# A change to a kernel

A Trainium2 kernel in Tile. Each change is traced through the code before it is run; then its result is given, and at the end why.

## The inputs

The reference program's inputs, by name, type and shape:

~~~text
x: float32 [6250, 256]
src: int32 [100000]
dst: int32 [100000]
edge_type_8: int32 [100000]
L0_gnn_W1: float32 [256, 128]
L0_gnn_b1: float32 [128]
L0_gnn_W2: float32 [128, 256]
L0_gnn_b2: float32 [256]
L0_ffn_router_w: float32 [8, 256]
L0_ffn_w1: float32 [8, 256, 256]
L0_ffn_b1: float32 [8, 256]
L0_ffn_w2: float32 [8, 256, 256]
L0_ffn_b2: float32 [8, 256]
L1_gnn_W: float32 [8, 256, 256]
L1_gnn_attn_src: float32 [8, 32]
L1_gnn_attn_dst: float32 [8, 32]
L1_ffn_Wr: float32 [256, 8]
L1_ffn_br: float32 [8]
L1_ffn_W1: float32 [8, 256, 512]
L1_ffn_b1: float32 [8, 512]
L1_ffn_W2: float32 [8, 512, 256]
L1_ffn_b2: float32 [8, 256]
L1_ffn_gamma: float32 [256]
L1_ffn_beta: float32 [256]
~~~

## The kernel

This version passes the check below. Parts that the changes do not touch are left out, as marked.

~~~python
from contextlib import ExitStack
import concourse.bass as bass
import concourse.tile as tile
from concourse import mybir
from concourse.masks import make_identity
from concourse._compat import with_exitstack
F32 = mybir.dt.float32
FR = mybir.dt.float32r
BF16 = mybir.dt.bfloat16
I32 = mybir.dt.int32
AF = mybir.ActivationFunctionType
ALU = mybir.AluOpType
AX = mybir.AxisListType
ET = mybir.EngineType
PSUM = bass.MemoryType.PSUM
DRAM = bass.MemoryType.DRAM
P = 128
N = 6250
NT = 49
NP = NT * P
D = 256
HID = 128
E = 100000
NB = 784
JB, PB = 7, 112
RECROWS = (NB + 1) * P
R = 8
H = 8
HD = 32
NX = 8
FF = 512
HW = D + H
BIG = 2.0 ** 100
CAP = 977.0
W = 80
GB = 4
NG = NB // GB
NW = NP + W
BB = 16
NBAT = NB // BB
PS = 119
NS = JB * PS
SK = NS // NT
CG = 2
FG = 4
# ... lines 46 to 52 stand in the diff
                        m_wr, m_br, m_w1, m_b1, m_w2, m_b2, m_gamma, m_beta, out):
    nc = tc.nc
    def bcast_row(ap, width):
        return bass.AP(tensor=ap.tensor, offset=ap.offset, ap=[[0, P], [1, width]])
    def gather(dst, table, idx):
        nc.gpsimd.indirect_dma_start(out=dst, out_offset=None, in_=table,
                                     in_offset=bass.IndirectOffsetOnAxis(ap=idx, axis=0))
    def registers(row, engines, high):
        _, vals = nc.values_load_multi_w_load_instructions(
            row, engines=engines, min_val=0, max_val=high,
            skip_runtime_bounds_check_because="clamped where they are computed")
        return vals
    dram = ctx.enter_context(tc.tile_pool(name="dram", bufs=1, space=DRAM))
    rec2 = dram.tile([RECROWS, 4], I32, name="rec2")
    blocks_tab = dram.tile([NB, P * 4], I32, name="blocks_tab")
    xb_tab = dram.tile([NP, D], F32, name="xb_tab")
    g1_tab = dram.tile([NP, HID], F32, name="g1_tab")
    g2_tab = dram.tile([NP, 3 * HID], BF16, name="g2_tab")
    x2_tab = dram.tile([NP, D], F32, name="x2_tab")
    h_tab = dram.tile([NP * R, HW], F32, name="h_tab")
    sdst_tab = dram.tile([NW, 3, R * H], BF16, name="sdst_tab")
    typ_tab = dram.tile([P, NB], F32, name="typ_tab")
    si_tab = dram.tile([P, NB], I32, name="si_tab")
    dloc_tab = dram.tile([P, NB], F32, name="dloc_tab")
    neg_tab = dram.tile([PB, JB * (2 * P + 2)], BF16, name="neg_tab")
    sd_tab = dram.tile([P, NB * H], F32, name="sd_tab")
    const = ctx.enter_context(tc.tile_pool(name="const", bufs=1))
    small = ctx.enter_context(tc.tile_pool(name="small", bufs=2))
    ident = const.tile([P, P], F32, name="ident")
    make_identity(nc, ident)
    identb = const.tile([P, P], BF16, name="identb")
    nc.vector.tensor_copy(identb, ident)
    prow_i = const.tile([P, 1], I32, name="prow_i")
    nc.gpsimd.iota(prow_i, pattern=[[0, 1]], base=0, channel_multiplier=1)
    pcol = const.tile([P, 1], F32, name="pcol")
    nc.vector.tensor_copy(pcol, prow_i)
    colf = const.tile([P, P], F32, name="colf")
    nc.gpsimd.iota(colf.bitcast(I32), pattern=[[1, P]], base=0, channel_multiplier=0)
    nc.vector.tensor_copy(colf, colf.bitcast(I32))
    ones = const.tile([P, P], F32, name="ones")
    nc.vector.memset(ones, 1.0)
    exp_i = const.tile([P, NX], F32, name="exp_i")
    nc.vector.tensor_scalar(exp_i, colf[:, :NX], -float(NX), None, op0=ALU.add)
    col8 = const.tile([P, P, 8], BF16, name="col8")
    nc.vector.tensor_copy(col8, colf[:, :, None].to_broadcast([P, P, 8]))
    base_f = const.tile([P, NG], F32, name="base_f")
    dinv = const.tile([P, NT], F32, name="dinv")
    rounds_i = const.tile([1, 1], I32, name="rounds_i")
    roff0 = const.tile([P, 1], F32, name="roff0")
    one_round = const.tile([P, 1], F32, name="one_round")
    base_i = const.tile([1, NG], I32, name="base_i")
    basef = const.tile([1, NG], F32, name="basef")
    roff = const.tile([P, 1], F32, name="roff")
    def rsqrt_steps(dst, src, eps, n):
        v = small.tile([P, n], F32, name="rs_v", tag=f"rs_v{n}")
        nc.vector.tensor_scalar(v, src, eps, None, op0=ALU.add)
        yield
        s = small.tile([P, n], F32, name="rs_s", tag=f"rs_s{n}")
        y = small.tile([P, n], F32, name="rs_y", tag=f"rs_y{n}")
        nc.vector.tensor_scalar(y.bitcast(I32), v.bitcast(I32), 1, None, op0=ALU.logical_shift_right)
        yield
        nc.vector.tensor_scalar(y.bitcast(I32), y.bitcast(I32), -1.0, float(0x5F3759DF), op0=ALU.mult, op1=ALU.add)
        yield
        for i in range(3):
            nc.vector.tensor_mul(s, y, y)
            yield
            nc.vector.scalar_tensor_tensor(s, s, -0.5, v, op0=ALU.mult, op1=ALU.mult)
            yield
            nc.vector.scalar_tensor_tensor(dst if i == 2 else y, s, 1.5, y, op0=ALU.add, op1=ALU.mult)
            yield
    def rsqrt(dst, src, eps, n):
        for _ in rsqrt_steps(dst, src, eps, n):
            pass
    def layernorm(dsts, tiles):
        n = len(tiles)
        mv = small.tile([P, n, 2], F32, name="ln_mv", tag=f"ln_mv{n}")
        for i, t in enumerate(tiles):
            st = small.tile([P, 6], F32, name="ln_st", bufs=4)
            nc.vector.bn_stats(st, t)
            nc.vector.bn_aggr(mv[:, i, :], st)
# ... lines 133 to 203 left out
                same = ep2.tile([P, P], F32, name="same")
# ... lines 205 to 215 left out
                at = ep2.tile([P, 1], F32, name="at")
# ... lines 217 to 322 left out
        ph = psAB.tile([P, FG, HID], F32, name="ph", tag="ph", bufs=2)
# ... lines 324 to 358 left out
    def conv_groups(groups, wp, pp):
        for g0 in range(groups.start, groups.stop, 16):
            gg = range(g0, min(g0 + 16, groups.stop))
# ... lines 362 to 510 left out
    with tc.tile_pool(name="stage", bufs=2, side="right") as sg:
# ... lines 512 to 522 left out
        mid = sg.tile([3 * NX, 2], F32, name="mid", bufs=1)
        nc.vector.tensor_scalar(mid[:, 0:1], pcol[:3 * NX], float(NX), None, op0=ALU.is_ge)
        nc.vector.tensor_scalar(mid[:, 1:2], pcol[:3 * NX], float(2 * NX), None, op0=ALU.is_lt)
        nc.vector.tensor_mul(mid[:, 0:1], mid[:, 0:1], mid[:, 1:2])
        b2l = sg.tile([3 * NX, D], F32, name="b2l", bufs=1)
        nc.vector.tensor_sub(b2l, b2s, b2h.bitcast(F32))
        nc.vector.tensor_scalar(b2l, b2l, mid[:, 0:1], None, op0=ALU.mult)
        nc.vector.tensor_scalar(mid[:, 1:2], mid[:, 0:1], -1.0, 1.0, op0=ALU.mult, op1=ALU.add)
        nc.vector.scalar_tensor_tensor(e_b2, b2h.bitcast(F32), mid[:, 1:2], b2l, op0=ALU.mult, op1=ALU.add)
# ... lines 532 to 582 left out
    psAB.release()
    def softmax8(wp, dst, src, n):
        m = wp.tile([P, n], F32, name="sm_m", tag=f"sm_m{n}")
        nc.vector.tensor_reduce(m, src, axis=AX.X, op=ALU.max)
        nc.vector.tensor_tensor(dst, src, m[:, :, None].to_broadcast([P, n, NX]), ALU.subtract)
        nc.scalar.activation(dst, dst, AF.Exp)
        nc.vector.tensor_reduce(m, dst, axis=AX.X, op=ALU.add)
        nc.vector.reciprocal(m, m)
        nc.vector.tensor_tensor(dst, dst, m[:, :, None].to_broadcast([P, n, NX]), ALU.mult)
    def top1(wp, src, n, which):
        best = wp.tile([P, n], F32, name="best", tag=f"best{which}_{n}")
        nc.vector.tensor_reduce(best, src, axis=AX.X, op=ALU.max)
        hot = wp.tile([P, n, NX], F32, name="hot", tag=f"hot{which}_{n}")
        nc.vector.tensor_tensor(hot, src, best[:, :, None].to_broadcast([P, n, NX]), ALU.is_equal)
        ex = exp_i[:, None, :].to_broadcast([P, n, NX])
        nc.vector.tensor_tensor(hot, hot, ex, ALU.mult)
        place_ = wp.tile([P, n], F32, name="place_", tag=f"place{which}_{n}")
        nc.vector.tensor_reduce(place_, hot, axis=AX.X, op=ALU.min)
        nc.vector.tensor_tensor(hot, ex, place_[:, :, None].to_broadcast([P, n, NX]), ALU.is_equal)
        return best, hot, place_
    def top2(wp, pr, n):
        b1_, h1_, p1_ = top1(wp, pr, n, 1)
        rest = wp.tile([P, n, NX], F32, name="rest", tag=f"rest{n}")
        nc.vector.scalar_tensor_tensor(rest, h1_, -2.0, pr, op0=ALU.mult, op1=ALU.add)
        b2_, h2_, p2_ = top1(wp, rest, n, 2)
        return (b1_, h1_, p1_), (b2_, h2_, p2_)
    BUFS = {"moe": 2, "rel": 1}
    with tc.tile_pool(name="wC", bufs=2) as wp, tc.tile_pool(name="psC", bufs=1, space=PSUM) as pp:
        for t0 in range(NP, NW, W):
            zpad = wp.tile([W, 3, R * H], BF16, name="zpad", bufs=1)
            nc.vector.memset(zpad, 0.0)
            nc.sync.dma_start(sdst_tab[t0:t0 + W, :, :], zpad)
        state = {"next": 0, "after": []}
        gelu_on = wp.tile([1, 1], F32, name="gelu_on", bufs=1)
        nc.vector.memset(gelu_on, 0.0)
        def idle(steps):
            for _ in range(steps):
                yield
        def one_hot(s):
            oh = wp.tile([P, P, 8], BF16, name="oh", tag="oh", bufs=2)
            nc.vector.tensor_tensor(oh, col8, dst_s[:, None, s:s + 8].to_broadcast([P, P, 8]), ALU.is_equal)
            return oh
        def slots(hi):
            for s in range(state["next"], hi):
                state["next"] = s + 1
                if s % 16 == 0:
                    m = min(16, NS + 7 - s)
                    state["regs"] = registers(off_s[0:1, s:s + m], (ET.DVE,), NP - P)
                if s % 8 == 0:
                    state["now"] = state["oh"] if s else one_hot(0)
                if s % 8 == 4 and s + 4 < NS:
                    state["oh"] = one_hot(s + 4)
                if s % 4 == 0:
                    state["msg"] = wp.tile([P, 4, 3, HID], BF16, name="msg2", tag="msg2", bufs=3)
                msg = state["msg"]
                gather(msg[:, s % 4].rearrange("p s f -> p (s f)"), g2_tab[:, :], src_s[:, s:s + 1])
                pc = pp.tile([P, P], F32, name="pc", tag="pc", bufs=3)
                for i in range(3):
                    nc.tensor.matmul(pc, msg[:, s % 4, i, :], state["now"][:, :, s % 8], start=(i == 0), stop=(i == 2))
                add_up(0)
                state["after"].append((state["regs"][s % 16], pc))
                yield
        def add_up(left):
            while len(state["after"]) > left:
                at, pc = state["after"].pop(0)
                av = acc[:, bass.ds(at, P)]
                nc.vector.tensor_tensor(av, av, pc, ALU.add)
        def features(tiles, n, nm, out_, both=None):
            z = wp.tile([P, CG, D], F32, name="z", tag="nat", bufs=2)
            mv = small.tile([P, n, 2], F32, name="ln_mv", tag=f"ln_mv{n}")
            for i, t in enumerate(tiles):
                st = small.tile([P, 6], F32, name="ln_st", bufs=4)
                nc.vector.bn_stats(st, t)
                nc.vector.bn_aggr(mv[:, i, :], st)
                yield
            rstd = small.tile([P, n], F32, name="ln_rstd", tag=f"ln_rstd{n}")
            off = small.tile([P, n], F32, name="ln_off", tag=f"ln_off{n}")
            yield from rsqrt_steps(rstd, mv[:, :, 1], 1e-5, n)
            nc.vector.scalar_tensor_tensor(off, mv[:, :, 0], -1.0, rstd, op0=ALU.mult, op1=ALU.mult)
            yield
# ... lines 663 to 668 stand in the diff
                for i, t in enumerate(tiles):
                    nc.scalar.activation(both[i], t, AF.Identity, bias=off[:, i:i + 1], scale=rstd[:, i:i + 1])
                    yield
            zt = [wp.tile([P, 2, CG * P], FR, name=f"zt{s}", tag=f"{nm}{s}", bufs=BUFS[nm]) for s in range(2)]
            pz = pp.tile([P, 2, CG * P], F32, name="pz", tag="pz", bufs=1)
            for k in range(2):
                for i in range(n):
                    nc.tensor.transpose(pz[:, k, i * P:(i + 1) * P], z[:, i, k * P:(k + 1) * P], ident)
                yield
            M = n * P
            for k in range(2):
                nc.scalar.activation(zt[0][:, k, :M], pz[:, k, :M], AF.Copy)
                yield
            yield from idle(1)
            for k in range(2):
                nc.vector.tensor_tensor(zt[1][:, k, :M], pz[:, k, :M], zt[0][:, k, :M].bitcast(F32), ALU.subtract)
                yield
            out_[nm] = zt
        def cols(ts2, k, a, b):
            return [t[:, k, a:b] for t in ts2]
        def begin(c):
            k0, n = c["k0"], c["n"]
            c["num"] = registers(perm[0:1, 0, k0:k0 + n], (ET.DVE,), NT - 1)
            c["node"] = registers(perm[0:1, 1, k0:k0 + n], (ET.DVE, ET.Activation, ET.SP), NP - P)
            c["row"] = registers(perm[0:1, 2, k0:k0 + n], (ET.SP,), (NP - P) * R)
            x1 = c["x1"] = wp.tile([P, CG, D], F32, name="x1", tag="x1", bufs=2)
            for i in range(n):
                nc.sync.dma_start(x1[:, i, :], xb_tab[bass.ds(c["node"][i], P), :])
        def chosen_before(c):
            k0, n = c["k0"], c["n"]
            add_up(0)
            if "x1" not in c:
                begin(c)
            num, node, x1 = c["num"], c["node"], c["x1"]
            ag = [wp.tile([P, CG, P], FR, name=f"ag{s}", tag=f"ag{s}", bufs=1) for s in range(2)]
            for i in range(n):
                split(ag[0][:, i, :], ag[1][:, i, :], acc[:, bass.ds(node[i], P)])
                yield
            yield from idle(3)
            for i in range(n):
                py = pp.tile([P, D], F32, name="py", tag="pz", bufs=1)
                product(py, [a[:, i, :] for a in ag], w2)
                yield
                nc.vector.scalar_tensor_tensor(x1[:, i, :], py, dinv[:, bass.ds(num[i], 1)], x1[:, i, :],
                                               op0=ALU.mult, op1=ALU.add)
                yield
            xo = c["xo"] = wp.tile([P, CG, D], F32, name="xo", tag="xo", bufs=3)
            yield from features([x1[:, i, :] for i in range(n)], n, "moe", c, [xo[:, i, :] for i in range(n)])
            zt = c["moe"]
            yield from idle(1)
            pl = pp.tile([P, CG, NX], F32, name="pl", tag="pz", bufs=1)
            for i in range(n):
                for k in range(2):
                    product(pl[:, i, :], cols(zt, k, i * P, (i + 1) * P), [w[:, k, :] for w in rwt], k == 0, k == 1)
            yield
            lg = c["lg"] = wp.tile([P, n, NX], F32, name="lg", tag=f"lg{n}")
            nc.vector.tensor_copy(lg, pl[:, :n, :])
            yield
        def largest(src, n, which):
            best = wp.tile([P, n], F32, name="best", tag=f"best{which}_{n}")
            nc.vector.tensor_reduce(best, src, axis=AX.X, op=ALU.max)
            yield
            hot = wp.tile([P, n, NX], F32, name="hot", tag=f"hot{which}_{n}")
            nc.vector.tensor_tensor(hot, src, best[:, :, None].to_broadcast([P, n, NX]), ALU.is_equal)
            yield
            ex = exp_i[:, None, :].to_broadcast([P, n, NX])
            nc.vector.tensor_tensor(hot, hot, ex, ALU.mult)
            yield
            place_ = wp.tile([P, n], F32, name="place_", tag=f"place{which}_{n}")
            nc.vector.tensor_reduce(place_, hot, axis=AX.X, op=ALU.min)
            yield
            nc.vector.tensor_tensor(hot, ex, place_[:, :, None].to_broadcast([P, n, NX]), ALU.is_equal)
            yield
            return best, hot
        def chosen_after(c):
            if c is not groups[-1]:
                begin(groups[c["i"] + 1])
            n, lg, xo = c["n"], c["lg"], c["xo"]
            pr = wp.tile([P, n, NX], F32, name="pr", tag=f"pr{n}")
            m = wp.tile([P, n], F32, name="sm_m", tag=f"sm_m{n}")
            nc.vector.tensor_reduce(m, lg, axis=AX.X, op=ALU.max)
            yield
            nc.vector.tensor_tensor(pr, lg, m[:, :, None].to_broadcast([P, n, NX]), ALU.subtract)
            yield
            nc.scalar.activation(pr, pr, AF.Exp)
            nc.scalar.activation(gelu_on, gelu_on, AF.Gelu)
            yield from idle(5)
            nc.vector.tensor_reduce(m, pr, axis=AX.X, op=ALU.add)
            yield
            nc.vector.reciprocal(m, m)
            yield
            nc.vector.tensor_tensor(pr, pr, m[:, :, None].to_broadcast([P, n, NX]), ALU.mult)
            yield
            v1, h1 = yield from largest(pr, n, 1)
            nc.vector.scalar_tensor_tensor(pr, h1, -2.0, pr, op0=ALU.mult, op1=ALU.add)
            yield
            v2, h2 = yield from largest(pr, n, 2)
            den = wp.tile([P, n], F32, name="den", tag=f"den{n}")
            nc.vector.tensor_add(den, v1, v2)
            yield
            nc.vector.tensor_scalar(den, den, 1e-12, None, op0=ALU.max)
            yield
            nc.vector.reciprocal(den, den)
            yield
            nc.vector.tensor_mul(v1, v1, den)
            nc.vector.tensor_mul(v2, v2, den)
            yield
            cw = c["cw"] = wp.tile([P, n, NX], F32, name="cw", tag=f"cw{n}")
            nc.vector.tensor_tensor(cw, h1, v1[:, :, None].to_broadcast([P, n, NX]), ALU.mult)
            nc.vector.tensor_tensor(h2, h2, v2[:, :, None].to_broadcast([P, n, NX]), ALU.mult)
            yield
            nc.vector.tensor_add(cw, cw, h2)
            yield
            cw3 = wp.tile([P, n, 3, NX], FR, name="cw3", tag=f"cw3{n}")
            nc.vector.tensor_copy(cw3[:, :, 0:2, :], cw[:, :, None, :].to_broadcast([P, n, 2, NX]))
            yield
            nc.vector.tensor_tensor(cw3[:, :, 2, :], cw, cw3[:, :, 0, :].bitcast(F32), ALU.subtract)
            yield
            yield from idle(2)
            pct = pp.tile([3 * NX, CG * P], F32, name="pct", tag="py", bufs=2)
            for i in range(n):
                nc.tensor.transpose(pct[:, i * P:(i + 1) * P], cw3[:, i].bitcast(F32).rearrange("p s e -> p (s e)"), ident)
            yield
# ... lines 792 to 798 stand in the diff
            yield
            nc.vector.tensor_add(xo[:, :n], xo[:, :n], pb[:, :n])
            yield
        def experts(c):
            n, M, xo, zt, cw = c["n"], c["n"] * P, c["xo"], c["moe"], c["cw"]
            late = []
            def step():
                for w in late:
                    w[0] -= 1
                while late and late[0][0] <= 0:
                    late.pop(0)[1]()
            def first(e, f, g):
                ph = pp.tile([P, CG * P], F32, name="ph", tag="ph", bufs=2)
                for k in range(2):
                    product(ph[:, :M], [w[:, e, k, f * P:(f + 1) * P] for w in e_w1], cols(zt, k, 0, M), k == 0, k == 1)
                gf = wp.tile([P, CG * P], F32, name="gf", tag="gf", bufs=2)
                nc.scalar.activation(gf[:, :M], ph[:, :M], AF.Gelu, bias=e_b1[:, e, f:f + 1])
                nc.scalar.activation(g[0][:, f, :M], gf[:, :M], AF.Copy)
                late.append([2, lambda: nc.vector.tensor_tensor(g[1][:, f, :M], gf[:, :M], g[0][:, f, :M].bitcast(F32),
                                                                ALU.subtract)])
            def second(e, i, g):
                py = pp.tile([P, D], F32, name="py2", tag="py", bufs=2)
                for f in range(2):
                    product(py, cols(g, f, i * P, (i + 1) * P), [w[:, e, f, :] for w in e_w2], f == 0, f == 1)
                late.append([1, lambda: nc.vector.scalar_tensor_tensor(
                    xo[:, i, :], py, cw[:, i, e:e + 1], xo[:, i, :], op0=ALU.mult, op1=ALU.add)])
            before = None
            for e in range(NX + 1):
                g = None
                if e < NX:
                    g = [wp.tile([P, 2, CG * P], FR, name=f"g{s}", tag=f"g{s}") for s in range(2)]
                    for f in range(2):
                        step()
                        first(e, f, g)
                        yield 6 * max(M, P) / 2.4
                if before:
                    for i in range(n):
                        step()
                        second(e - 1, i, before)
                        yield 6 * D / 2.4
                before = g
            step()
            assert not late
            c["done"] = True
        def normed(c):
            assert c["done"]
            xo = [c["xo"][:, i, :] for i in range(c["n"])]
            for i in range(c["n"]):
                nc.sync.dma_start(x2_tab[bass.ds(c["node"][i], P), :], xo[i])
            yield from features(xo, c["n"], "rel", c)
        def relations(c):
            node, row, zt = c["node"], c["row"], c["rel"]
            for i in range(c["n"]):
                zi = [cols(zt, k, i * P, (i + 1) * P) for k in range(2)]
                ps_ = pp.tile([P, 2, R, H], F32, name="ps_", tag="py", bufs=2)
                for k in range(2):
                    product(ps_.rearrange("p s r h -> p (s r h)"), zi[k], cols(wt, k, R * D, NA), k == 0, k == 1)
                yield 6 * P / 2.4
                sc = wp.tile([P, 2, R, H], F32, name="sc", tag="sc", bufs=2)
                so = wp.tile([P, 3, R * H], BF16, name="so", tag="so")
                pd = sc[:, 1].rearrange("p r h -> p (r h)")
                hv = h_tab[bass.ds(row[i], P * R), :].rearrange("(p r) f -> p r f", r=R)
                before = None
                def keep(q, ph):
                    ho = wp.tile([P, 2, HW], F32, name="ho", tag="ho", bufs=3)
                    if q == 0:
                        nc.vector.tensor_copy(sc, ps_)
                    nc.scalar.activation(ho[:, :, :D], ph, AF.Copy)
                    nc.vector.tensor_copy(ho[:, :, D:], sc[:, 0, 2 * q:2 * q + 2, :])
                    nc.sync.dma_start(hv[:, 2 * q:2 * q + 2, :], ho)
                    if q == 1:
                        nc.vector.tensor_copy(so[:, 0, :], pd)
                        nc.vector.tensor_tensor(pd, pd, so[:, 0, :], ALU.subtract)
                    if q == 2:
                        nc.vector.tensor_copy(so[:, 1, :], pd)
                        nc.vector.tensor_tensor(so[:, 2, :], pd, so[:, 1, :], ALU.subtract)
                        nc.sync.dma_start(sdst_tab[bass.ds(node[i], P), :, :], so)
                for q in range(4):
                    ph = pp.tile([P, 2, D], F32, name="phr", tag="ph", bufs=2)
                    for k in range(2):
                        product(ph.rearrange("p r f -> p (r f)"), zi[k], cols(wt, k, q * 512, (q + 1) * 512), k == 0, k == 1)
                        if k == 1:
                            keep(q, ph)
                        yield 3 * 512 / 2.4
        def interleave(parts):
            (main, total), sides = parts[0], [list(s) + [0] for s in parts[1:]]
            at = 0.0
            for cost in main:
                at += cost
                for s in sides:
                    steps, number, lo, hi, done = s
                    due = number * min(max((at / total - lo) / (hi - lo), 0.0), 1.0)
                    while s[4] < due and s[0] is not None:
                        if next(s[0], s) is s:
                            s[0] = None
                        s[4] += 1
            for s in sides:
                if s[0] is not None:
                    for _ in s[0]:
                        pass
        def chain(*gens):
            for g in gens:
                yield from g
        sizes = [1]
        while sum(sizes) < NT - 1:
            sizes.append(min(CG, NT - 1 - sum(sizes)))
        sizes.append(1)
        groups = [dict(i=i, k0=sum(sizes[:i]), n=n) for i, n in enumerate(sizes)]
        ng = len(groups)
        def group_slots(i):
            return slots(SK * (groups[i]["k0"] + groups[i]["n"])) if i < ng else iter(())
        def exp_cost(n):
            return NX * 2 * 6 * n * P / 2.4 + NX * n * 6 * D / 2.4
        def rel_cost(n):
            return n * (6 * P + 4 * 6 * 512) / 2.4
        with tc.manual_schedule(engines={ET.PE, ET.DVE, ET.Activation}):
            for _ in group_slots(0):
                pass
            for i in range(ng + 2):
                ce = groups[i - 1] if 1 <= i <= ng else None
                cr = groups[i - 2] if i >= 2 else None
                ta, tb = exp_cost(ce["n"]) if ce else 0.0, rel_cost(cr["n"]) if cr else 0.0
                nsl = SK * groups[i + 1]["n"] if i + 1 < ng else 0
                if i == 0:
                    def timed():
                        for _ in group_slots(1):
                            yield 1.0
                    interleave([(timed(), float(nsl)), (chosen_before(groups[0]), NCB, 0.0, 0.5),
                                (chosen_after(groups[0]), NCA, 0.5, 1.0)])
                    continue
                def main():
                    if ce:
                        yield from experts(ce)
                    if cr:
                        yield from relations(cr)
                half = ta / (ta + tb)
                sides = []
                if i < ng:
                    mid = half + 0.06 if ce and cr else 0.5
                    sides.append((chosen_before(groups[i]), NCB, 0.0, mid - 0.01))
                    sides.append((chosen_after(groups[i]), NCA, mid, 1.0))
                sides.append((group_slots(i + 1), nsl, 0.0, 1.0))
                if ce:
                    sides.append((normed(ce), NNO, half + 0.01, 1.02))
                interleave([(main(), ta + tb)] + sides)
    wts.release()
    slot_pool.release()
    acc_pool.release()
    acc_pool = tc.alloc_tile_pool(name="acc3_pool", bufs=1)
    acc = acc_pool.tile([P, 3, NW], F32, name="acc3")
    nc.any.memset(acc, 0.0)
    with tc.tile_pool(name="att1", bufs=1) as fp, \
            tc.tile_pool(name="att", bufs=2) as wp, \
            tc.tile_pool(name="att_ps", bufs=1, space=PSUM) as pp:
        typf = fp.tile([P, NB], F32, name="typf2")
        si_i = fp.tile([P, NB], I32, name="si_i2")
        dloc = fp.tile([P, NB], F32, name="dloc2")
        negf = fp.tile([PB, JB, 2 * P + 2], BF16, name="negf2")
        nc.sync.dma_start(negf.rearrange("p j c -> p (j c)"), neg_tab[:, :])
        for v, tab in ((typf, typ_tab), (si_i, si_tab), (dloc, dloc_tab)):
            nc.sync.dma_start(v, tab[:, :])
        sel = fp.tile([H, 3, P], F32, name="sel")
        for j, (per, base) in enumerate(((HD, 0), (HD, P), (1, 0))):
            si = fp.tile([H, P], I32, name="si", tag="si", bufs=2)
            nc.gpsimd.iota(si, pattern=[[1, P]], base=base, channel_multiplier=-per)
            nc.vector.tensor_scalar(sel[:, j], si, 0.0, None, op0=ALU.is_ge)
            nc.vector.scalar_tensor_tensor(sel[:, j], si, float(per), sel[:, j], op0=ALU.is_lt, op1=ALU.mult)
        of_head = fp.tile([P, H], F32, name="of_head")
        hi_ = fp.tile([P, H], I32, name="hi_")
        nc.gpsimd.iota(hi_, pattern=[[-1, H]], base=H, channel_multiplier=1)
        nc.vector.tensor_scalar(hi_, hi_, H - 1, None, op0=ALU.bitwise_and)
        nc.vector.tensor_scalar(of_head, hi_, 0.0, None, op0=ALU.is_equal)
        of_block = fp.tile([P, BB], F32, name="of_block")
        bi_ = fp.tile([P, BB], I32, name="bi_")
        nc.gpsimd.iota(bi_, pattern=[[-H, BB]], base=0, channel_multiplier=1)
        nc.vector.tensor_scalar(of_block, bi_, 0.0, None, op0=ALU.is_ge)
        nc.vector.scalar_tensor_tensor(of_block, bi_, float(H), of_block, op0=ALU.is_lt, op1=ALU.mult)
        block_rows = fp.tile([PB, PB * H], BF16, name="block_rows")
        nc.vector.tensor_copy(block_rows.rearrange("p (b h) -> p b h", h=H),
                              ident[:PB, :PB, None].to_broadcast([PB, PB, H]))
        wide = [fp.tile([W, 3 * P], F32, name=f"wide{i}") for i in range(3)]
        for w_ in wide:
            nc.vector.memset(w_, 0.0)
        rel = fp.tile([P, R], F32, name="rel")
        nc.vector.scalar_tensor_tensor(rel, colf[:, :R], 1.0, one_round[:, 0:1].to_broadcast([P, R]),
                                       op0=ALU.add, op1=ALU.mult)
        nc.vector.tensor_scalar(rel, rel, -1.0, None, op0=ALU.add)
        last_round = fp.tile([P, 1], F32, name="last_round")
        def one_hot(g):
            oh = wp.tile([P, GB, W], F32, name="oh", tag="oh", bufs=OHS)
            nc.vector.tensor_tensor(oh, colf[:, None, :W].to_broadcast([P, GB, W]),
                                    dloc[:, g * GB:(g + 1) * GB, None].to_broadcast([P, GB, W]), ALU.is_equal)
            return oh
        def target_scores(oh, win, psd):
            pt = pp.tile([W, GB, P], F32, name="pt", tag="pt")
            for b in range(GB):
                nc.tensor.transpose(pt[:, b, :], oh[:, b, :], ident)
            ot = wp.tile([W, GB, P], BF16, name="ot", tag="ot")
            nc.scalar.activation(ot, pt, AF.Copy)
            for b in range(GB):
                for i in range(3):
                    nc.tensor.matmul(psd[:, b, :], ot[:, b, :], win[:, i, :], start=(i == 0), stop=(i == 2))
        def of_relation(dst, psd, mask, n):
            sdm = wp.tile([P, 2 * GB, R, H], F32, name="sdm", tag="sdm")
            nc.vector.tensor_tensor(sdm[:, :n], psd.rearrange("p b (r h) -> p b r h", r=R),
                                    mask[:, :, :, None].to_broadcast([P, n, R, H]), ALU.mult)
            nc.vector.tensor_reduce(dst, sdm[:, :n].rearrange("p b r h -> p b h r"), axis=AX.X, op=ALU.add)
        zs = fp.tile([P, BB * H], F32, name="zs")
        nc.vector.memset(zs, 0.0)
        nc.sync.dma_start(sd_tab.rearrange("p (k c) -> p k c", c=BB * H),
                          zs[:, None, :].to_broadcast([P, NBAT, BB * H]))
        with tc.If(n_rounds > 1):
            first_round(dloc)
            with tc.For_i(0, n_rounds, 1):
                next_round(dloc)
                for g in range(NG):
                    (b_sp,) = registers(base_i[0:1, g:g + 1], (ET.SP,), NP)
                    win = wp.tile([W, 3, R * H], BF16, name="win", tag="win", bufs=8)
                    nc.sync.dma_start(win, sdst_tab[bass.ds(b_sp, W), :, :])
                    psd = pp.tile([P, 2 * GB, R * H], F32, name="psd", tag="psd")
                    target_scores(one_hot(g), win, psd[:, :GB, :])
                    allm = wp.tile([P, GB, R], F32, name="allm", tag="mask")
                    nc.vector.tensor_tensor(allm, typf[:, g * GB:(g + 1) * GB, None].to_broadcast([P, GB, R]),
                                            colf[:, None, :R].to_broadcast([P, GB, R]), ALU.is_equal)
# ... lines 1023 to 1112 left out
                self.ph = pp.tile([H, 2, BB], F32, name="ph", tag="pchain")
# ... lines 1114 to 1233 left out
        def all_batches():
            nc.vector.memset(carry, -BIG)
            table, before = [], None
            for k in range(NBAT):
                before = Batch(k, before)
                for at, part in before.parts():
                    table.append((k * PERIOD + at, len(table), part))
# ... lines 1241 to 1404 left out
                    ph = pp.tile([P, CG * P], F32, name="ph", tag="ph")
# ... lines 1406 to 1415 left out
                py = pp.tile([P, D], F32, name="py", tag="py")
# ... lines 1417 to 1428 left out
def kernel(**inputs):
    import numpy as np
    import concourse.bacc as bacc
    from concourse.bass_utils import run_bass_kernel_spmd
# ... lines 1433 to 1460 left out
    for name, a in arrays.items():
        a = np.ascontiguousarray(a)
        fed[f"in_{name}"] = a
        args.append(nc.dram_tensor(f"in_{name}", a.shape, mybir.dt.from_np(a.dtype), kind="ExternalInput").ap())
    args.append(nc.dram_tensor("out_0", (N, D), F32, kind="ExternalOutput").ap())
# ... lines 1466 to 1469 left out
~~~

## The check

Each version is built for the chip and then run in the instruction-level simulator with its race detector on. The run must end, and the outputs must be finite and agree with the reference within bounds. A version can fail by a data race, a semaphore race, a deadlock, NaN or inf, wrong values, a read of memory that it has not written, or a refusal by the build. The simulator fills memory that was never written with NaN and refuses most reads of bytes that still belong to an earlier tile. Tile gives a tile its slot at its first write; tiles of one tag take their slots in the order in which the code first writes them, while other ready work may be reordered; a deadlock over slots is found when the kernel is built.

## Change 1, to the kernel above

~~~diff
--- before.py
+++ after.py
@@ -46,7 +46,7 @@
 ROWS = 12
 OHS = 14
 INTO = 13.2
-NCB, NCA, NNO = 40, 37, 23
+NCB, NCA, NNO = 52, 48, 32
 @with_exitstack
 def kernel_body(ctx: ExitStack, tc: tile.TileContext, x, rec, g_w1, g_b1, g_w2, g_b2,
                         rw_t, f_w1, f_b1, f_w2, f_b2, a_w, a_wt, a_att,
@@ -663,6 +663,7 @@
             for i, t in enumerate(tiles):
                 nc.scalar.activation(z[:, i, :], t, AF.Identity, bias=off[:, i:i + 1], scale=rstd[:, i:i + 1])
                 yield
+            yield from idle(1)
             if both:
                 nc.vector.tensor_scalar(rstd, rstd, 1.0, None, op0=ALU.add)
                 yield
@@ -792,7 +793,7 @@
             cwt = wp.tile([3 * NX, CG * P], FR, name="cwt", tag="cwt", bufs=1)
             nc.vector.tensor_copy(cwt[:, :n * P], pct[:, :n * P])
             yield
-            yield from idle(1)
+            yield from idle(2)
             pb = pp.tile([P, CG, D], F32, name="pb", tag="py", bufs=2)
             for i in range(n):
                 nc.tensor.matmul(pb[:, i, :], cwt[:, i * P:(i + 1) * P], e_b2, start=True, stop=True)
~~~

### Trace

1. Hunks in order.
   - `NCB, NCA, NNO = 52, 48, 32` (was 40, 37, 23) alters how fast `interleave` advances `chosen_before`, `chosen_after` and `normed`.
   - `yield from idle(1)` in `features` adds one empty step between the `z` activations and what follows.
   - `idle(2)` in `chosen_after` adds one empty step before the `pb` matmuls.
   - No shape, tag or operand is altered. What moves is the traced order of instructions on PE, DVE and Activation, which `tc.manual_schedule(engines={ET.PE, ET.DVE, ET.Activation})` covers.

2. Counts for n=2.
   - `chosen_before`: 2 split, 3 idle, 4 for `py`, 28 in `features`, then idle, `pl` and `lg`: 40 yields.
   - `chosen_after`: 37 yields with the new idle.
   - `features` inside `normed`: bn 1-2, rsqrt 3-14, `off` 15, `z` 16-17, idle 18, transposes 19-20, `zt[0]` 21-22, idle 23, `zt[1]` 24-25.
   - Numbers above the true counts only make a side finish early, since `next(s[0], s) is s` ends it.

3. Could `chosen_after` start before `c["lg"]` exists? `chosen_before` has `hi = mid - 0.01`. There `due` is 52, above 40, so it has ended, and `chosen_after` starts only past `mid`. Closed. The idle steps emit nothing, so they add no operand.

4. Could `normed` meet `assert c["done"]` too early? The last expert yield leaves at/total equal to `half`, and `lo` is `half + 0.01`. The next pull of `main` runs `c["done"] = True` before any relation cost is added. Closed. At i=1, `half` is 1, so `normed` runs only in the final drain.

5. Where does `normed(ce)` write `zt`? The tile line has `tag=f"{nm}{s}", bufs=BUFS[nm]`, and `BUFS = {"moe": 2, "rel": 1}`. The new "rel0" therefore needs the single slot that `relations(cr)` still reads through `zi`, up to its last product, i=n-1, q=3, k=1. The question is how many products are traced after the `zt[0]` write.

6. Trip i=2: ce has n=2 and cr has n=1.
   - ta = 20480, tb = 5440, total 25920, half 0.7901, lo 0.8001, width 0.2199.
   - Step 21 needs a fraction above 20/32 = 0.625, so `at` above about 24300. The relation yields are 20800, then every 640: q2k0 at 24000, q2k1 at 24640. The write follows q2k1, after `keep(2, ph)` is traced.
   - q3 takes q1's "ph" slot, whose reader `keep(1, ph)` is already ahead on Activation. This trip progresses.

7. Trip i=3, and the middle trips: both n=2.
   - ta = 20480, tb = 10880, total 31360, half 0.6531, lo 0.6631, width 0.3569.
   - The threshold for step 21 is about 27790. Block i=0 ends at 25920; block i=1 yields at 26240, 26880 (q0k0), 27520 (q0k1), 28160 (q1k0). At 28160 the fraction is 0.658 and due is 21.06, so 22 steps have run. Both `zt[0]` activations are traced after q1k0, before q1k1 and `keep(1, ph)`.

8. Does that order close a cycle?
   - Activation reaches `nc.scalar.activation(zt[0][:, k, :M], ...)` and must wait for the old "rel0", whose last reader is PE's q3k1 product.
   - PE can do q1k1, and q2 in the other buffer of `tag="ph", bufs=2`. q3's first matmul needs q1's buffer.
   - That buffer is freed by `nc.scalar.activation(ho[:, :, :D], ph, AF.Copy)` of `keep(1, ph)`, which stands behind the `zt[0]` write on Activation. The Trainium skill's PSUM page says the ScalarE queue is strict FIFO, so the copy cannot pass.
   - Cycle: `zt[0]` write, q3 product, q1 copy, `zt[0]` write.

9. Check against the old numbers. With 23 and no idle, `zt[0]` was steps 20-21. At q3k0 (at 30720) the fraction was 0.887, due 20.4, so 21 steps had run. Only q3k1 came after, and it writes a `ph` buffer already held from k=0, so the old order had no cycle. The added idle moves the write one step later; 32 moves it far earlier.

10. Remaining place: the last trips. With ce n=1 and cr n=2 the write may shift, but trip i=3 is met first. `pz` has no second user there, since `chosen_after` uses "py".

11. Weighing: the cycle is fixed by traced order on manually scheduled engines, not by timing. Slots are assigned when building, so a deadlock report at the build is forecast.

Verdict before the run: it deadlocks (chance of passing: 5 in 100).

### Result

The version deadlocked.

~~~text
DeadlockException: Deadlock detected!
Tile zt0_15742 (needed by I-15762, InstActivation from kernel.py::681) is waiting for a slot of tag 'rel0' of pool 'wC' (bufs=1); all of that tag's slots are held by zt0_14794.
Tile phr_15814 (needed by I-15815, InstMatmult from kernel.py::145) is waiting for a slot of tag 'ph' of pool 'psC' (bufs=2); all of that tag's slots are held by phr_15749, phr_15786.
Tile msg2_16171 (needed by I-16174, InstDMACopy from kernel.py::58) is waiting for a slot of tag 'msg2' (without tag= or offset=, a tile's tag is its name) of pool 'wC' (bufs=3); all of that tag's slots are held by msg2_15818, msg2_15929, msg2_16078.
If the tiles on a line above must be live at the same time, raise bufs= for their tag or give some of them another tag.
  line 1467, in kernel: with tile.TileContext(nc, schedule_with_timeline_sim=True) as tc:
~~~

## Trying a fix

Steps 5, 7 and 8 found it: `zt0_15742` awaits `rel0`, held by `zt0_14794`; `phr_15814` is q3, and `phr_15749` and `phr_15786` are q1 and q2. `NNO = 32` is at fault. A smaller NNO must put the write after `keep(1, ph)`; more `rel` buffers would cost SBUF.

~~~diff
--- before.py
+++ after.py
@@ -47,5 +47,5 @@
 OHS = 14
 INTO = 13.2
-NCB, NCA, NNO = 52, 48, 32
+NCB, NCA, NNO = 52, 48, 24
 @with_exitstack
 def kernel_body(ctx: ExitStack, tc: tile.TileContext, x, rec, g_w1, g_b1, g_w2, g_b2,
~~~

With 24, a middle trip has 20 steps due at q2k1 and 22 at q3k0, so `zt[0]` is traced after q3 holds its buffer. In the trip with ce n=1 and cr n=2, step 19 follows q2k0, already behind `keep(1, ph)`. Both idles, 52 and 48 stay; `chosen_after` ends before these writes. The remaining risk is another slot cycle among left-out lines or from the earlier sides; a pass is likely. Chance of passing: 88 in 100.

The patched version passed the check.

The pass confirms that `NNO` = 24 cures the slot cycle with both idles, 52 and 48 kept; the patched version was not run on a chip. It adds no dependency or buffer. It gives up the earlier tracing of `normed` that 32 asked for, so part of that overlap in the traced order is gone. The single "rel" buffer remains, so a later change of a count or an idle can bring the cycle back.

## Why change 1 failed

The deciding rule is traced order on the engines named in `tc.manual_schedule`: a write that waits for a slot must not be traced ahead of work on its own engine that the slot's last reader needs. The rule comes from the code and fits the message, which does not name the trip; i=3 is by count. Before the change, `keep(1, ph)` was traced ahead of both `zt[0]` writes, so q3 could take its buffer. The msg2 line is likely a consequence, as its readers are PE matmuls queued behind q3.

On a chip. The build stops while the instructions are being ordered, so no program exists and nothing reaches a chip.

The trace in hindsight. The forecast before the run was right. Steps 5, 7 and 8 decided it, and their counts hold.

Step 9 is false in "Only q3k1 came after". With 23 and `zt[0]` at steps 20-21, due at 30080 is 19.08, so step 20 had already run. The first `zt[0]` write preceded both q3 products. No cycle arose because `keep(1, ph)` was ahead of it.

Step 8 leaned on the chip's ScalarE FIFO; at build the order is that of `manual_schedule`, whose inner rule is not printed. Step 10 left the last trips uncounted. Its "`pz` has no second user there" passes over `chosen_before(groups[25])`, whose `py`, `features` and `pl` use tag "pz" in the trip with ce n=1 and cr n=2; by count it ends before `normed` reaches its transposes, so nothing follows from it. The patched version passed, so the parts of the change that it keeps hold no second fault; the other trips at `NNO` = 32 were not run past the first one.

To carry over. When a step count or an idle step in interleaved generators changes, recount where the write to a single-buffered tag lands in the traced order. On manually scheduled engines, check that the evacuating copies which the slot's last reader depends on, and which run on the engine of that write, are traced before it.
